# A change to a kernel

A Trainium2 kernel in raw Bass. Each change is traced through the code before it is run; then its result is given, and at the end why.

## The inputs

From the reference program:

~~~python
kernel_name = 'mk_gnn_resnorm_d4_gnn_r16_7b1b7b'
~~~

The reference program's inputs, by name, type and shape:

~~~text
x: float32 [3125, 128]
src: int32 [100000]
dst: int32 [100000]
edge_attr_16: float32 [100000, 16]
edge_type_9: int32 [100000]
L0_gnn_W0: float32 [128, 256]
L0_gnn_b0: float32 [256]
L0_gnn_W1: float32 [256, 256]
L0_gnn_b1: float32 [256]
L0_gnn_W2: float32 [256, 128]
L0_gnn_b2: float32 [128]
L1_gnn_W_msg: float32 [2, 256, 256]
L1_gnn_b_msg: float32 [2, 256]
L1_gnn_W_ih: float32 [2, 384, 256]
L1_gnn_W_hh: float32 [2, 384, 128]
L1_gnn_b_ih: float32 [2, 384]
L1_gnn_b_hh: float32 [2, 384]
L2_gnn_W_msg: float32 [128, 128]
L2_gnn_b_msg: float32 [128]
L2_gnn_edge_embed: float32 [9, 128]
L2_gnn_W_ih: float32 [384, 128]
L2_gnn_W_hh: float32 [384, 128]
L2_gnn_b_ih: float32 [384]
L2_gnn_b_hh: float32 [384]
L3_gnn_Wq: float32 [128, 128]
L3_gnn_bq: float32 [128]
L3_gnn_Wk: float32 [128, 128]
L3_gnn_bk: float32 [128]
L3_gnn_Wv: float32 [128, 128]
L3_gnn_bv: float32 [128]
L3_gnn_We: float32 [16, 128]
L3_gnn_Wskip: float32 [128, 128]
L3_gnn_bskip: float32 [128]
L3_gnn_Wbeta: float32 [384, 1]
~~~

## The kernel

This version passes the check below. Parts that the changes do not touch are left out, as marked.

~~~python
from contextlib import ExitStack
import concourse.bass as bass
import concourse.mybir as mybir
import numpy as np
ALU = mybir.AluOpType
ACT = mybir.ActivationFunctionType
AX = mybir.AxisListType
F32, BF16, F16 = mybir.dt.float32, mybir.dt.bfloat16, mybir.dt.float16
I32, U8 = mybir.dt.int32, mybir.dt.uint8
P = 128
N, E, D = 3125, 100000, 128
NTYPE = 9
DE = 16
W = 112
NB = -(-N // W)
NP = NB * W
LASTROWS = N - (NB - 1) * W
BPC = 4
CH = BPC * W
NCH = NP // CH
ECOLS = -(-E // P)
ETAIL = E - (P - 1) * ECOLS
TG = 4
GE = TG * P
NG = P * ECOLS // GE + NB
REC = 20
R_SRC, R_DSTI, R_DSTC, R_TYPE = 16, 17, 18, 19
NO_SRC, NO_TYPE, NO_DST = float(W + 3), 100.0, 1e4
CENTER = NP // 2
MAGIC = 1.5 * 2.0 ** 23
HEADS, HD = 4, 32
QW = D + HEADS * DE + HEADS
MW = D + HEADS
EPS_LN = 1e-5
# ... lines 35 to 37 left out
NBIAS = 23
class Progress:
    def __init__(self, sem):
        self.sem, self.n = sem, 0
    def mark(self, ins):
        self.n += 1
        ins.then_inc(self.sem, 1)
        return (self.sem, self.n)
class Slot:
    def __init__(self, sem):
        self.sem, self.n = sem, 0
    def mark(self, ins):
        self.n += 16
        ins.then_inc(self.sem, 16)
        return (self.sem, self.n)
NOT_YET = "not issued yet"
def need(engine, *tokens):
    for t in tokens:
        if t is not None:
            assert t is not NOT_YET, "the producer comes later in the program"
            engine.wait_ge(t[0], t[1])
class Ctx:
    def __init__(self, nc, ctx, io):
        self.nc, self.ctx, self.io = nc, ctx, io
        self.pe, self.dve, self.act, self.pool, self.sp = nc.tensor, nc.vector, nc.scalar, nc.gpsimd, nc.sync
        self.PE, self.DVE, self.ACT, self.POOL = (
            Progress(ctx.enter_context(nc.semaphore(n))) for n in ("pe_done", "dve_done", "act_done", "pool_done"))
    def slot(self, name):
        return Slot(self.ctx.enter_context(self.nc.semaphore(name)))
    def dram(self, name, shape, dt):
        return self.nc.dram_tensor(name, shape, dt, kind="Internal").ap()
def edge_rows(ap, cols=1):
    whole = ap[0:(P - 1) * ECOLS * cols].rearrange("(p j) -> p j", j=ECOLS * cols)
    tail = ap[(P - 1) * ECOLS * cols:E * cols].rearrange("(p j) -> p j", p=1)
    return [(0, 112, whole[0:112, :]), (112, P - 1, whole[112:P - 1, :]), (P - 1, P, tail)]
def sort_edges(c, bins, flags):
    nc, sp, act, dve, pool, pe = c.nc, c.sp, c.act, c.dve, c.pool, c.pe
    with ExitStack() as st:
        def sb(name, shape, dt=F32):
            return st.enter_context(nc.sbuf_tensor(name, shape, dt))
        rec = sb("rec", [P, ECOLS, REC])
        fill = sb("fill", [P, NG * TG, REC])
        EC = 98
# ... lines 81 to 90 left out
        tot = st.enter_context(nc.psum_tensor("tot", [P, NB], F32))
        pre = st.enter_context(nc.psum_tensor("pre", [P, NB], F32))
# ... lines 93 to 181 left out
        flags["ready"] = c.DVE.mark(dve.tensor_copy(flags["lasti"][:, :], last[0:1, :]))
# ... lines 183 to 209 left out
SPANS = [(0, 2), (2, 4), (4, 6), (6, NCH)]
ALL_SPANS = (1 << len(SPANS)) - 1
FIRST = 1 << len(SPANS)
def build_counts(c, recs, flags, at, t_recs, lastslot):
    nc, sp, act, dve, pool, pe = c.nc, c.sp, c.act, c.dve, c.pool, c.pe
    ND, NS = 3, 3
    with ExitStack() as st:
        def sb(name, shape, dt=F32):
            return st.enter_context(nc.sbuf_tensor(name, shape, dt))
# ... lines 219 to 222 left out
        ident = sb("ident_b", [P, P], BF16)
        ones = sb("ones_s", [P, P])
        in_span, touched = sb("in_span", [P, NG, TG]), sb("touched", [P, NG])
        code, codei = sb("code", [1, NG]), sb("codei", [1, NG], I32)
        src1 = sb("src1", [P, NS, TG, P], BF16)
        dst1 = sb("dst1", [P, ND, TG, NP], BF16)
        acc = sb("acc", [P, NP])
        lastg = sb("lastg", [P, NG])
        zeros = sb("zeros", [P, CH], BF16)
        junk = sb("junk", [P, max(GE, NG)])
        lastrun = sb("lastrun", [P, NG])
        seen = sb("seen", [P, NG])
        marker = sb("marker", [1, NG + 1])
        ps = st.enter_context(nc.psum_tensor("ps_cnt", [P, NCH, 512], F32))
        psT = st.enter_context(nc.psum_tensor("psT", [P, 1024], BF16))
        touched_ps = ps[:, 0, 0:NG]
        s_at = c.slot("s_at")
        t_ones = c.DVE.mark(dve.memset(ones[:, :], 1.0))
        t_zero = c.DVE.mark(dve.memset(zeros[:, :], 0.0))
        t_mark = c.DVE.mark(dve.memset(marker[:, :], 0.0))
        t_code = c.DVE.mark(dve.memset(code[:, :], 0.0))
        c.POOL.mark(pool.iota(iota_w[:, :], [[1, W]], base=0, channel_multiplier=0, allow_small_or_imprecise_dtypes=True))
        c.POOL.mark(pool.iota(iota_t[:, :], [[1, NTYPE]], base=0, channel_multiplier=0, allow_small_or_imprecise_dtypes=True))
        c.POOL.mark(pool.iota(iota_n[:, :], [[1, NP]], base=-CENTER, channel_multiplier=0, allow_small_or_imprecise_dtypes=True))
        c.POOL.mark(pool.iota(order[:, :, :], [[1, TG], [TG, P]], base=1, channel_multiplier=0, allow_small_or_imprecise_dtypes=True))
        c.POOL.mark(pool.iota(gbase[:, :], [[GE, NG]], base=0, channel_multiplier=0, allow_small_or_imprecise_dtypes=True))
        c.POOL.mark(pool.memset(src1[:, :, :, :], 0.0))
        t = c.POOL.mark(pool.memset(ident[:, :], 0.0))
        need(pool, t)
        t_cst = c.POOL.mark(pool.affine_select(out=ident[:, :], in_=ident[:, :], compare_op=ALU.not_equal, fill=1.0,
                                               base=0, pattern=[[-1, P]], channel_multiplier=1))
        need(dve, t_cst, t_recs)
        need(pe, t_cst, t_ones)
        need(act, t_mark)
        need(sp, flags["ready"])
        targets = recs[:, :, :, R_DSTC]
        t_touched = None
        for s, (c0, c1) in enumerate(SPANS):
            need(dve, t_touched)
            t = c.DVE.mark(dve.tensor_scalar(in_span[:, :, :], targets, float(c0 * CH - CENTER), None, ALU.is_ge))
            need(dve, t)
            t = c.DVE.mark(dve.scalar_tensor_tensor(out=in_span[:, :, :], in0=targets, scalar=float(c1 * CH - CENTER),
                                                    in1=in_span[:, :, :], op0=ALU.is_lt, op1=ALU.mult))
            need(dve, t)
            t = c.DVE.mark(dve.tensor_reduce(touched[:, :], in_span[:, :, :], AX.X, ALU.max))
            need(pe, t)
            t = c.PE.mark(pe.matmul(touched_ps, ones[:, :], touched[:, :], start=True, stop=True))
            need(dve, t)
            t_touched = c.DVE.mark(dve.tensor_scalar(seen[:, :], touched_ps, 0.0, float(1 << s), ALU.is_gt, ALU.mult))
            need(dve, t_touched, t_code)
            t_code = c.DVE.mark(dve.tensor_tensor(code[:, :], code[:, :], seen[0:1, :], ALU.add))
        t = c.DVE.mark(dve.tensor_scalar(lastg[0:1, :], flags["same"][0:1, :], -float(FIRST), float(FIRST), ALU.mult, ALU.add))
        need(dve, t)
        t = c.DVE.mark(dve.tensor_tensor(code[:, :], code[:, :], lastg[0:1, :], ALU.add))
        need(dve, t)
        t_code = c.DVE.mark(dve.tensor_copy(codei[:, :], code[:, :]))
        need(pe, t_code, t_touched, t_zero)
        need(dve, t_code)
        t_hot, t_src, t_used, t_order, t_at, t_evac = ([NOT_YET] * NG for _ in range(6))
        def flag(engine, tile, g, top):
            return engine.value_load(tile[0:1, g:g + 1], min_val=0, max_val=top)
        def targets_one_hot(g, c0, c1):
            for t in range(TG):
                dve.tensor_scalar(dst1[:, g % ND, t, c0 * CH:c1 * CH], iota_n[:, c0 * CH:c1 * CH],
                                  recs[:, g, t, R_DSTC:R_DSTC + 1], None, ALU.is_equal)
        def add_products(g, c0, c1):
            for t in range(TG):
                for ch in range(c0, c1):
                    pe.matmul(ps[:, ch, 0:CH], src1[:, g % NS, t, :], dst1[:, g % ND, t, ch * CH:(ch + 1) * CH],
                              start=False, stop=True, skip_group_check=True)
        def one_hots(g):
            spans = codes["dve"]
            if g + 1 < NG:
                codes["dve"] = flag(dve, codei, g + 1, FIRST + ALL_SPANS)
            free = t_used[g - ND] if g >= ND else None
            for s, (c0, c1) in enumerate(SPANS):
                with dve.If((spans >> s) & 1):
                    need(dve, free)
                    targets_one_hot(g, c0, c1)
            need(dve, free)
            dve.tensor_tensor(src1[:, g % NS, :, 0:W], iota_w[:, :].unsqueeze(1).to_broadcast([P, TG, W]),
                              recs[:, g, :, R_SRC:R_SRC + 1].to_broadcast([P, TG, W]), ALU.is_equal)
            t_hot[g] = c.DVE.mark(dve.tensor_tensor(src1[:, g % NS, :, W:W + NTYPE], iota_t[:, :].unsqueeze(1).to_broadcast([P, TG, NTYPE]),
                                                    recs[:, g, :, R_TYPE:R_TYPE + 1].to_broadcast([P, TG, NTYPE]), ALU.is_equal))
        def products(g):
            spans = codes["pe"]
            if g + 1 < NG:
                codes["pe"] = flag(pe, codei, g + 1, FIRST + ALL_SPANS)
            with pe.If(spans >= FIRST):
                need(pe, t_evac[g - 1] if g else None)
                for ch in range(NCH):
                    pe.matmul(ps[:, ch, 0:CH], ident[:, :], zeros[:, :], start=True, stop=True, skip_group_check=True)
            for s, (c0, c1) in enumerate(SPANS):
                with pe.If((spans >> s) & 1):
                    need(pe, t_hot[g])
                    add_products(g, c0, c1)
            need(pe, t_hot[g], t_order[g - 1] if g else None)
            for t in range(TG):
                tr = pe.transpose(psT[:, t * P:(t + 1) * P], src1[:, g % NS, t, :], ident[:, :])
            t_used[g] = c.PE.mark(tr)
        def evacuate(g):
            is_last = codes["act"]
            if g + 1 < NG:
                codes["act"] = flag(act, flags["lasti"], g + 1, 1)
            need(act, t_used[g])
            with act.If(is_last):
                need(act, t_at[g - 1] if g else None)
                for ch in range(NCH):
                    act.activation(acc[:, ch * CH:(ch + 1) * CH], ps[:, ch, 0:CH], ACT.Copy)
            t_evac[g] = c.ACT.mark(act.activation(marker[:, g + 1:g + 2], marker[:, 0:1], ACT.Copy))
            b = flag(sp, flags["blki"], g, NB - 1)
            is_last = flag(sp, flags["lasti"], g, 1)
            need(sp, t_evac[g])
            t_at[g] = s_at.mark(sp.dma_start(at[bass.ds(b * P, P), :], acc[:, :], cond=is_last))
        def last_slots(g):
            need(dve, t_used[g])
            t_order[g] = c.DVE.mark(dve.tensor_tensor_reduce(
                junk[:, 0:GE], psT[:, 0:GE], order[:, :, :].rearrange("p t k -> p (t k)"), 1.0, 0.0, ALU.mult, ALU.max, lastg[:, g:g + 1]))
        codes = {"dve": flag(dve, codei, 0, FIRST + ALL_SPANS), "pe": flag(pe, codei, 0, FIRST + ALL_SPANS),
                 "act": flag(act, flags["lasti"], 0, 1)}
        one_hots(0)
        one_hots(1)
        for g in range(NG):
# ... lines 346 to 349 left out
            products(g)
            evacuate(g)
        last_slots(NG - 1)
        need(dve, t_order[-1])
        t = c.DVE.mark(dve.tensor_scalar(seen[:, :], lastg[:, :], 0.0, None, ALU.is_gt))
        need(dve, t)
        t = c.DVE.mark(dve.tensor_tensor(seen[:, :], seen[:, :], gbase[:, :], ALU.mult))
        need(dve, t)
        t = c.DVE.mark(dve.tensor_tensor(lastg[:, :], lastg[:, :], seen[:, :], ALU.add))
        need(dve, t)
        t_run = c.DVE.mark(dve.tensor_tensor_scan(lastrun[:, :], flags["same"][:, :], lastg[:, :], 0.0, ALU.mult, ALU.max))
        need(dve, t_run)
        t_sel = c.DVE.mark(dve.tensor_tensor(lastrun[:, :], lastrun[:, :], flags["last"][:, :], ALU.mult))
        need(dve, t_sel)
        for b in range(NB):
            t = c.DVE.mark(dve.scalar_tensor_tensor(out=junk[:, 0:NG], in0=flags["blk"][:, :], scalar=float(b), in1=lastrun[:, :],
                                                    op0=ALU.is_equal, op1=ALU.mult))
            need(dve, t)
            t = c.DVE.mark(dve.tensor_reduce(lastslot["f"][:, b:b + 1], junk[:, 0:NG], AX.X, ALU.max))
            need(dve, t)
        t = c.DVE.mark(dve.tensor_scalar(lastslot["f"][:, :], lastslot["f"][:, :], -1.0, 0.0, ALU.add, ALU.max))
        need(dve, t)
        lastslot["ready"] = c.DVE.mark(dve.tensor_copy(lastslot["i"][:, :], lastslot["f"][:, :]))
        need(dve, lastslot["ready"])
        return [t_at[-1]]
def layers(c, at, t_at, x3_out):
    nc, sp, act, dve, pool, pe, io = c.nc, c.sp, c.act, c.dve, c.pool, c.pe, c.io
    NRING = 3
    with ExitStack() as st:
        def sb(name, shape, dt=F32):
            return st.enter_context(nc.sbuf_tensor(name, shape, dt))
        ps = st.enter_context(nc.psum_tensor("ps", [P, 8, 512], F32))
        ring = sb("ring", [P, NRING, NP])
        resT, degT, zT, hT = (sb(n, [P, NP]) for n in ("resT", "degT", "zT", "hT"))
        dinvT = x3_out
        wideT = sb("wideT", [P, 2, NP])
        xn = sb("xn", [P, NB, 2 * D])
        tmp = sb("tmp", [P, 2, 6, CH])
        dinvn = sb("dinvn", [P, NB])
        ident, ones, mean_w = sb("ident", [P, P]), sb("ones", [P, P]), sb("mean_w", [P, P])
        eps = sb("eps", [P, 1])
        bias = sb("bias", [P, NBIAS])
        gbias = sb("gbias", [P, 3, 4])
        w0, w1, w2 = sb("w0", [P, 2 * D]), sb("w1", [P, 2, 2 * D]), sb("w2", [P, 2, D])
        l1_msg, l1_ih, l1_hh = sb("l1_msg", [P, 2, 2, 2 * D]), sb("l1_ih", [P, 2, 2, 3 * D]), sb("l1_hh", [P, 2, 3 * D])
        l2_msg, l2_ih, l2_hh = sb("l2_msg", [P, D]), sb("l2_ih", [P, 3 * D]), sb("l2_hh", [P, 3 * D])
        rowb = sb("rowb", [1, 5 * D])
        s_w, s_x, s_types, s_emb = c.slot("s_w"), c.slot("s_x"), c.slot("s_types"), c.slot("s_emb")
        s_ring = [c.slot(f"s_ring{i}") for i in range(NRING)]
        for out, in_ in ((w0[:, :], io["w0"]), (w1[:, :, :], io["w1"].rearrange("(k p) n -> p k n", p=P)),
                         (w2[:, :, :], io["w2"].rearrange("(k p) n -> p k n", p=P)),
                         (l1_hh[:, :, :], io["l1_hh"].rearrange("t p n -> p t n")),
                         (l2_msg[:, :], io["l2_msg"]), (l2_ih[:, :], io["l2_ih"]), (l2_hh[:, :], io["l2_hh"]),
                         (bias[:, :], io["bias"]), (rowb[:, :], io["rowb"])):
            s_w.mark(act.dma_start(out, in_))
        for t in range(2):
            s_w.mark(act.dma_start(l1_msg[:, t, :, :], io["l1_msg"][t, :, :].rearrange("(k p) n -> p k n", p=P)))
            t_w = s_w.mark(act.dma_start(l1_ih[:, t, :, :], io["l1_ih"][t, :, :].rearrange("(k p) n -> p k n", p=P)))
        xin = xn[:, :, 0:D]
        t0 = c.DVE.mark(dve.memset(xn[:, NB - 1, :], 0.0))
        t1 = c.DVE.mark(dve.memset(ones[:, :], 1.0))
        t2 = c.DVE.mark(dve.memset(mean_w[:, :], 1.0 / D))
        t2 = c.DVE.mark(dve.memset(eps[:, :], EPS_LN))
        t3 = c.POOL.mark(pool.memset(ident[:, :], 0.0))
        need(pool, t3)
        t_ident = c.POOL.mark(pool.affine_select(out=ident[:, :], in_=ident[:, :], compare_op=ALU.not_equal, fill=1.0,
                                                 base=0, pattern=[[-1, P]], channel_multiplier=1))
        need(act, t0)
        s_x.mark(act.dma_start(xin[0:W, 0:NB - 1, :], io["x"][0:(NB - 1) * W, :].rearrange("(b p) f -> p b f", p=W)))
        t_x = s_x.mark(act.dma_start(xin[0:LASTROWS, NB - 1, :], io["x"][(NB - 1) * W:N, :]))
        HB = NB // 2
        need(sp, *t_at)
        for b in range(NB):
            r = (b % HB) * NTYPE
            t_ty = s_types.mark(sp.dma_start(ring[r:r + NTYPE, b // HB, :], at[b * P + W:b * P + W + NTYPE, :]))
        KT = HB * NTYPE
        bank_free = [None] * 8
        need(pe, t_ty, t1, t_ident, t_x, t_w)
        need(dve, t_w, t_x)
        need(act, t1, t2, t_w)
        def cols(ch):
            return slice(ch * CH, (ch + 1) * CH)
        def block_cols(b):
            return slice(b * W, (b + 1) * W)
        t_deg = []
        for ch in range(NCH):
            for h in range(2):
                mm = pe.matmul(ps[:, ch, 0:CH], ones[0:KT, :], ring[0:KT, h, cols(ch)], start=(h == 0), stop=(h == 1))
            t = c.PE.mark(mm)
            need(act, t)
            bank_free[ch] = c.ACT.mark(act.activation(degT[:, cols(ch)], ps[:, ch, 0:CH], ACT.Copy))
            t_deg.append(bank_free[ch])
        for b in range(NB):
            for h in range(2):
                mm = pe.matmul(ps[0:W, 7, b:b + 1], ring[0:KT, h, block_cols(b)], ones[0:KT, 0:1], start=(h == 0), stop=(h == 1))
        t_degn = c.PE.mark(mm)
        ring_free = [t_degn] * NRING
        def one_over_root(out, in_, *tokens):
            need(dve, *tokens)
            t = c.DVE.mark(dve.tensor_scalar(out, in_, 1.0, None, ALU.add))
            need(act, t)
            t = c.ACT.mark(act.activation(out, out, ACT.Sqrt))
            need(dve, t)
            return c.DVE.mark(dve.reciprocal(out, out))
        t_dinvn = bank_free[7] = one_over_root(dinvn[0:W, :], ps[0:W, 7, 0:NB], t_degn)
        t_dinv = [one_over_root(dinvT[:, cols(ch)], degT[:, cols(ch)], t_deg[ch]) for ch in range(NCH)]
        t_res = []
        for ch in range(NCH):
            need(pe, bank_free[ch])
            for b in range(ch * BPC, (ch + 1) * BPC):
                mm = pe.transpose(ps[:, ch, (b % BPC) * W:(b % BPC + 1) * W], xin[0:W, b, :], ident[0:W, 0:W])
            t = c.PE.mark(mm)
            need(act, t)
            bank_free[ch] = c.ACT.mark(act.activation(resT[:, cols(ch)], ps[:, ch, 0:CH], ACT.Copy))
            t_res.append(bank_free[ch])
        need(dve, t_res[-1], t_dinvn)
        t = c.DVE.mark(dve.tensor_tensor(xin[0:W, :, :], xin[0:W, :, :], dinvn[0:W, :].unsqueeze(2).to_broadcast([W, NB, D]), ALU.mult))
        t_xn = [t] * NB
        state = {"block": 0}
        def times_counts(f0, rows, t_xn, self_loops=False):
            for ch in range(NCH):
                need(pe, bank_free[ch])
            for b in range(NB):
                r = state["block"] % NRING
                state["block"] += 1
                need(sp, ring_free[r])
                t = s_ring[r].mark(sp.dma_start(ring[:, r, :], at[b * P:(b + 1) * P, :]))
                need(pe, t, t_xn[b])
                for ch in range(NCH):
                    mm = pe.matmul(ps[:, ch, 0:CH], xn[0:rows, b, f0:f0 + D], ring[0:rows, r, cols(ch)],
                                   start=(b == 0), stop=(b == NB - 1))
                ring_free[r] = c.PE.mark(mm)
                if b == NB - 2 and self_loops:
                    need(pe, t_xn[NB - 1])
                    for i in range(NB):
                        pe.matmul(ps[:, i // BPC, (i % BPC) * W:(i % BPC + 1) * W], xn[0:W, i, f0:f0 + D], ident[0:W, 0:W],
                                  start=False, stop=False, skip_group_check=True)
            return [ring_free[r]] * NCH
        bank_turn = {"n": 0}
        def next_bank():
            bank_turn["n"] = (bank_turn["n"] + 1) % 8
            need(pe, bank_free[bank_turn["n"]])
            return bank_turn["n"]
        def to_nodes(srcs, weights, width, t_src, evac, bias_row=None, rows_free=None):
            out = []
            for b in range(NB):
                k7 = next_bank()
                need(pe, *t_src[b // BPC])
                if bias_row is not None:
                    pe.matmul(ps[0:W, k7, 0:width], ones[0:1, 0:W], bias_row, start=True, stop=False)
                for k, (s, w) in enumerate(zip(srcs, weights)):
                    mm = pe.matmul(ps[0:W, k7, 0:width], s[:, block_cols(b)], w, start=(k == 0 and bias_row is None),
                                   stop=(k == len(srcs) - 1))
                t = c.PE.mark(mm)
                bank_free[k7] = evac(k7, b, t)
                out.append(bank_free[k7])
            return out
        def norm(y, out, t_y):
            res = []
            for ch in range(NCH):
# ... lines 510 to 527 left out
                res.append(t_tmp[ch % 2])
            return res
        t_tmp = [None, None]
        t_ps = times_counts(0, W, t_xn, self_loops=True)
        t_z = []
        for ch in range(NCH):
            need(dve, t_ps[ch], t_dinv[ch])
            bank_free[ch] = c.DVE.mark(dve.tensor_tensor(zT[:, cols(ch)], ps[:, ch, 0:CH], dinvT[:, cols(ch)], ALU.mult))
            t_z.append(bank_free[ch])
        t_wide = []
        for ch in range(NCH):
            for half in range(2):
                k7 = next_bank()
                need(pe, t_z[ch])
                t = c.PE.mark(pe.matmul(ps[:, k7, 0:CH], w0[:, half * D:(half + 1) * D], zT[:, cols(ch)], start=True, stop=True))
                need(act, t)
                bank_free[k7] = c.ACT.mark(act.activation(wideT[:, half, cols(ch)], ps[:, k7, 0:CH], ACT.Relu,
                                                          bias=bias[:, B_L0_0 + half:B_L0_0 + half + 1]))
            t_wide.append((bank_free[k7],))
        def scaled(width):
            def evac(k7, b, t):
                need(dve, t)
                return c.DVE.mark(dve.tensor_scalar(xn[0:W, b, 0:width], ps[0:W, k7, 0:width], dinvn[0:W, b:b + 1], None, ALU.mult))
            return evac
        t_xn = to_nodes([wideT[:, 0, :], wideT[:, 1, :]], [w1[:, 0, :], w1[:, 1, :]], 2 * D, t_wide, scaled(2 * D))
        t_wide = [None] * NCH
        for half in range(2):
            t_ps = times_counts(half * D, W, t_xn, self_loops=True)
            for ch in range(NCH):
                need(dve, t_ps[ch])
                t = bank_free[ch] = c.DVE.mark(dve.tensor_tensor(wideT[:, half, cols(ch)], ps[:, ch, 0:CH], dinvT[:, cols(ch)], ALU.mult))
                need(act, t)
                t = c.ACT.mark(act.activation(wideT[:, half, cols(ch)], wideT[:, half, cols(ch)], ACT.Relu,
                                              bias=bias[:, B_L0_1 + half:B_L0_1 + half + 1]))
                t_wide[ch] = (t,)
        t_xn = to_nodes([wideT[:, 0, :], wideT[:, 1, :]], [w2[:, 0, :], w2[:, 1, :]], D, t_wide, scaled(D))
        t_ps = times_counts(0, W, t_xn, self_loops=True)
        t_y = []
        for ch in range(NCH):
            need(dve, t_ps[ch])
            t = bank_free[ch] = c.DVE.mark(dve.tensor_tensor(zT[:, cols(ch)], ps[:, ch, 0:CH], dinvT[:, cols(ch)], ALU.mult))
            need(dve, t)
            t_y.append(c.DVE.mark(dve.scalar_tensor_tensor(out=zT[:, cols(ch)], in0=zT[:, cols(ch)], scalar=bias[:, B_L0_2:B_L0_2 + 1],
                                                           in1=resT[:, cols(ch)], op0=ALU.add, op1=ALU.add)))
        t_res = norm(zT, resT, t_y)
        for k, b0 in enumerate((B_L1, B_L1 + 6, B_L2)):
            t = c.DVE.mark(dve.tensor_tensor(gbias[:, k, 0:2], bias[:, b0:b0 + 2], bias[:, b0 + 3:b0 + 5], ALU.add))
            need(dve, t)
            t = c.DVE.mark(dve.tensor_scalar(gbias[:, k, 2:3], gbias[:, k, 1:2], -1.0, None, ALU.mult))
        t_gb = t
        need(act, t_gb)
        def gru(k, b0, ins, w_ih, w_hh, h, out, t_in, masked):
            res = []
            for ch in range(NCH):
# ... lines 582 to 615 left out
        for step in range(2):
            for ch in range(NCH):
                k7 = next_bank()
                need(pe, t_h[ch])
                for b in range(ch * BPC, (ch + 1) * BPC):
                    mm = pe.transpose(ps[0:W, k7, (b % BPC) * P:(b % BPC + 1) * P], h[:, block_cols(b)], ident[:, :])
                t = c.PE.mark(mm)
                need(act, t)
                bank_free[k7] = c.ACT.mark(act.activation(xn[0:W, ch * BPC:(ch + 1) * BPC, 0:D],
                                                          ps[0:W, k7, :].rearrange("p (b f) -> p b f", f=D), ACT.Copy))
                for b in range(BPC):
                    t_xn[ch * BPC + b] = bank_free[k7]
            t_ps = times_counts(0, W, t_xn)
            t_z = []
            for ch in range(NCH):
                need(act, t_ps[ch])
                bank_free[ch] = c.ACT.mark(act.activation(zT[:, cols(ch)], ps[:, ch, 0:CH], ACT.Copy))
                t_z.append(bank_free[ch])
            t_agg = []
            for ch in range(NCH):
                dh = tmp[:, ch % 2, 5, :]
                need(dve, t_h[ch], t_agg[ch - 2][0] if ch >= 2 else None)
                t_dh = c.DVE.mark(dve.tensor_tensor(dh, h[:, cols(ch)], degT[:, cols(ch)], ALU.mult))
                for half in range(2):
# ... lines 640 to 655 left out
        for ch in range(NCH):
            need(dve, t_h[ch])
            t_y.append(c.DVE.mark(dve.tensor_tensor(zT[:, cols(ch)], hT[:, cols(ch)], resT[:, cols(ch)], ALU.add)))
        t_res = norm(zT, resT, t_y)
        need(act, t_ps[0])
        for b in range(NB):
            t_emb = s_emb.mark(act.dma_start(xn[W:W + NTYPE, b, 0:D], io["emb"]))
        def plain(k7, b, t):
            need(dve, t)
            return c.DVE.mark(dve.tensor_copy(xn[0:W, b, 0:D], ps[0:W, k7, 0:D]))
        t_xn = to_nodes([resT], [l2_msg[:, :]], D, [(t,) for t in t_res], plain, bias_row=rowb[0:1, 4 * D:5 * D])
        need(pe, t_emb)
        t_ps = times_counts(0, W + NTYPE, t_xn)
        t_z = []
        for ch in range(NCH):
            need(act, t_ps[ch])
            bank_free[ch] = c.ACT.mark(act.activation(zT[:, cols(ch)], ps[:, ch, 0:CH], ACT.Copy))
            t_z.append((bank_free[ch],))
        t_h = gru(2, B_L2, [zT], [l2_ih[:, :]], l2_hh[:, :], resT, hT, t_z, False)
        t_y = []
        for ch in range(NCH):
            need(dve, t_h[ch])
            t_y.append(c.DVE.mark(dve.tensor_tensor(zT[:, cols(ch)], hT[:, cols(ch)], resT[:, cols(ch)], ALU.add)))
        t_x3 = norm(zT, x3_out, t_y)
        return t_x3
def attention(c, recs, load_records, bins, flags, lastslot, x3T, t_x3, out):
    nc, sp, act, dve, pool, pe, io = c.nc, c.sp, c.act, c.dve, c.pool, c.pe, c.io
# ... lines 683 to 685 left out
    with ExitStack() as st:
        def sb(name, shape, dt=F32, where=None):
            return (where or st).enter_context(nc.sbuf_tensor(name, shape, dt))
        xs, x3n = sb("xs", [P, NB, D]), sb("x3n", [P, NB, D])
        wb = sb("wb", [P, 3, D])
        ident = sb("ident4", [P, P])
# ... lines 692 to 697 left out
        t_ident = c.POOL.mark(pool.affine_select(out=ident[:, :], in_=ident[:, :], compare_op=ALU.not_equal, fill=1.0,
                                                 base=0, pattern=[[-1, P]], channel_multiplier=1))
        t_iota = c.POOL.mark(pool.iota(iota_w[:, :], [[1, W]], base=0, channel_multiplier=0, allow_small_or_imprecise_dtypes=True))
        t_eps = c.DVE.mark(dve.memset(eps[:, :], EPS_LN))
        with ExitStack() as st2:
# ... lines 703 to 710 left out
            ps = st2.enter_context(nc.psum_tensor("ps4", [P, 8, 512], F32))
# ... lines 712 to 747 left out
            def q_feature_major(ch):
                need(pe, bank_free[5])
                t = c.PE.mark(pe.matmul(ps[:, 5, 0:CH], w4[:, 0:D], x3T[:, ch * CH:(ch + 1) * CH], start=True, stop=True))
                need(act, t, t_prodq[ch - 2] if ch >= 2 else None)
                bank_free[5] = t_qT[ch] = c.ACT.mark(act.activation(qT[:, ch % 2, :], ps[:, 5, 0:CH], ACT.Identity, bias=bq[:, 0:1]))
            def q_times_we(ch):
                bank = 6 + ch % 2
                need(pe, t_qT[ch], bank_free[bank])
                for i in range(BPC):
                    mm = pe.matmul(ps[0:W, bank, i * HEADS * DE:(i + 1) * HEADS * DE], qT[:, ch % 2, i * W:(i + 1) * W], we4[:, :], start=True, stop=True)
                t_prodq[ch] = c.PE.mark(mm)
                need(act, t_prodq[ch])
                bank_free[bank] = t_q[ch] = c.ACT.mark(act.activation(
                    qn[0:W, ch * BPC:(ch + 1) * BPC, D:D + HEADS * DE],
                    ps[0:W, bank, 0:BPC * HEADS * DE].rearrange("p (b f) -> p b f", b=BPC), ACT.Copy, scale=scale))
# ... lines 763 to 800 left out
        NKV, NQ, NS = 4, 3, 4
        with ExitStack() as st2:
# ... lines 803 to 810 left out
            psT = st2.enter_context(nc.psum_tensor("psT4", [P, 2, 512], F32))
            psQ = st2.enter_context(nc.psum_tensor("psQ", [P, 2, -(-TG // 2), 512], F32))
            psO = st2.enter_context(nc.psum_tensor("psO", [P, 2, 512], F32))
# ... lines 814 to 822 left out
            def sources(g):
                need(dve, t_sum[g - NS] if g >= NS else None)
                t_src1[g] = c.DVE.mark(dve.tensor_tensor(src1[:, g % NS, :, :], iota_w[:, :].unsqueeze(1).to_broadcast([P, TG, W]),
                                                         recs[:, g, :, R_SRC:R_SRC + 1].to_broadcast([P, TG, W]), ALU.is_equal))
            def fetch(g):
                need(pool, t_msgs[g - NKV] if g >= NKV else None)
                for t in range(TG):
                    t_kv[g] = s_g[g % NKV].mark(pool.indirect_dma_start(
                        kv[:, g % NKV, t, :], None, kv_d,
                        bass.IndirectOffsetOnAxis(ap=recs[:, g, t, R_DSTI:R_DSTI + 1].bitcast(mybir.dt.uint32), axis=0)))
                b = sp.value_load(flags["blki"][0:1, g:g + 1], min_val=0, max_val=NB - 1)
                need(sp, t_Q[g - NQ] if g >= NQ else None)
                t_qb[g] = s_qb[g % NQ].mark(sp.dma_start(qb[0:W, g % NQ, :], q_d[bass.ds(b * W, W), :]))
            def turn(g):
                need(pe, t_src1[g], t_srcT[g - 2] if g >= 2 else None)
                for t in range(TG):
                    mm = pe.transpose(psT[0:W, g % 2, t * P:(t + 1) * P], src1[:, g % NS, t, :], ident[:, :])
                t_T[g] = c.PE.mark(mm)
                need(act, t_T[g], t_Q[g - 3] if g >= 3 else None)
                t_srcT[g] = c.ACT.mark(act.activation(srcT[0:W, g % 3, :], psT[0:W, g % 2, 0:GE], ACT.Copy))
            def spread(g):
                need(pe, t_srcT[g], t_qb[g], t_prod[g - 2] if g >= 2 else None)
                for t in range(TG):
                    mm = pe.matmul(psQ[:, g % 2, t // 2, (t % 2) * 256:(t % 2) * 256 + QW], srcT[0:W, g % 3, t * P:(t + 1) * P],
                                   qb[0:W, g % NQ, :], start=True, stop=True)
                t_Q[g] = c.PE.mark(mm)
# ... lines 849 to 913 left out
        NPIECE = 4
        BPP = NB // NPIECE
# ... lines 916 to 976 left out
def build(nc, io, out):
    with ExitStack() as ctx:
        c = Ctx(nc, ctx, io)
        def sb(name, shape, dt=F32):
            return ctx.enter_context(nc.sbuf_tensor(name, shape, dt))
        bins = c.dram("bins", (NG * GE, REC), F32)
        at = c.dram("at", (NB * P, NP), F32)
        lastslot = {"f": sb("lastslot_f", [P, NB]), "i": sb("lastslot_i", [P, NB], I32)}
        flags = {k: sb("group_" + k, [P, NG]) for k in ("blk", "same", "last")}
        flags["blki"], flags["lasti"] = sb("group_blki", [1, NG], I32), sb("group_lasti", [1, NG], I32)
        s_recs = c.slot("s_recs")
        def load_records(recs):
            return s_recs.mark(c.sp.dma_start(recs[:, :, :, :].rearrange("p g t r -> p g (t r)"),
                                              bins.rearrange("(g p t) r -> p g (t r)", p=P, t=TG)))
        t_scattered = sort_edges(c, bins, flags)
        need(c.sp, t_scattered)
        nc.all_engine_barrier()
        with nc.sbuf_tensor("recs", [P, NG, TG, REC], F32) as recs:
            t_at = build_counts(c, recs, flags, at, load_records(recs), lastslot)
            need(c.sp, *t_at)
            nc.all_engine_barrier()
        x3T = sb("x3T", [P, NP])
        t_x3 = layers(c, at, t_at, x3T)
        nc.all_engine_barrier()
        with nc.sbuf_tensor("recs4", [P, NG, TG, REC], F32) as recs:
            attention(c, recs, lambda: load_records(recs), bins, flags, lastslot, x3T, t_x3, out)
def kernel(**inputs):
    import concourse.bacc as bacc
    from concourse.bass_utils import run_bass_kernel_spmd
    nc = bacc.Bacc("TRN2", target_bir_lowering=False, num_devices=1)
    arrays, io = {}, {}
    for name, a in laid_out(inputs).items():
        arrays["in_" + name] = a
        io[name] = nc.dram_tensor("in_" + name, a.shape, mybir.dt.from_np(a.dtype), kind="ExternalInput").ap()
    out = nc.dram_tensor("out", (N, D), F32, kind="ExternalOutput").ap()
    build(nc, io, out)
    return run_bass_kernel_spmd(nc, [arrays], core_ids=[0]).results[0]["out"]
# ... lines 1014 to 1037 left out
~~~

## The check

Each version is built for the chip and then run in the instruction-level simulator with its race detector on. The run must end, and the outputs must be finite and agree with the reference within bounds. A version can fail by a data race, a semaphore race, a deadlock, NaN or inf, wrong values, a read of memory that it has not written, or a refusal by the build. The simulator fills memory that was never written with NaN and refuses most reads of bytes that still belong to an earlier tile. The race detector takes semaphore waits and drains, with what follows from them, as order. Queue order serves between TensorE's matmuls and transposes, except in the row-tile case below; on another engine it does not order a compute instruction's write after an earlier compute instruction's read, whatever the distance. It also counts as data races, when nothing orders them, two engines on one PSUM bank and 32-partition quadrant, reads included; two matmuls from different row tiles of one tiling mode into one bank and quadrant; and two Pool instructions in which different Q7 cores both read or both write the same 16 partitions, the cores being counted from each operand's start partition. A wait on an engine's compute instruction covers its earlier compute instructions. Most reads of SBUF or PSUM bytes last written under another tensor's name are refused, padding included.

## Change 1, to the kernel above

~~~diff
--- before.py
+++ after.py
@@ -232,13 +232,16 @@
         junk = sb("junk", [P, max(GE, NG)])
         lastrun = sb("lastrun", [P, NG])
         seen = sb("seen", [P, NG])
-        marker = sb("marker", [1, NG + 1])
+        marker, marker2, marker3 = sb("marker", [1, NG + 1]), sb("marker2", [1, NG]), sb("marker3", [1, NG])
+        hi, lo = sb("hi", [P, NP], BF16), sb("lo", [P, NP], BF16)
+        peak = sb("peak", [P, NP], BF16)
         ps = st.enter_context(nc.psum_tensor("ps_cnt", [P, NCH, 512], F32))
         psT = st.enter_context(nc.psum_tensor("psT", [P, 1024], BF16))
         touched_ps = ps[:, 0, 0:NG]
         s_at = c.slot("s_at")
         t_ones = c.DVE.mark(dve.memset(ones[:, :], 1.0))
         t_zero = c.DVE.mark(dve.memset(zeros[:, :], 0.0))
+        t_peak = c.DVE.mark(dve.memset(peak[:, :], 0.0))
         t_mark = c.DVE.mark(dve.memset(marker[:, :], 0.0))
         t_code = c.DVE.mark(dve.memset(code[:, :], 0.0))
         c.POOL.mark(pool.iota(iota_w[:, :], [[1, W]], base=0, channel_multiplier=0, allow_small_or_imprecise_dtypes=True))
@@ -254,6 +257,7 @@
         need(dve, t_cst, t_recs)
         need(pe, t_cst, t_ones)
         need(act, t_mark)
+        need(pool, t_peak, flags["ready"])
         need(sp, flags["ready"])
         targets = recs[:, :, :, R_DSTC]
         t_touched = None
@@ -278,7 +282,7 @@
         t_code = c.DVE.mark(dve.tensor_copy(codei[:, :], code[:, :]))
         need(pe, t_code, t_touched, t_zero)
         need(dve, t_code)
-        t_hot, t_src, t_used, t_order, t_at, t_evac = ([NOT_YET] * NG for _ in range(6))
+        t_hot, t_used, t_order, t_at, t_evac, t_hi, t_lo = ([NOT_YET] * NG for _ in range(7))
         def flag(engine, tile, g, top):
             return engine.value_load(tile[0:1, g:g + 1], min_val=0, max_val=top)
         def targets_one_hot(g, c0, c1):
@@ -326,20 +330,33 @@
                 codes["act"] = flag(act, flags["lasti"], g + 1, 1)
             need(act, t_used[g])
             with act.If(is_last):
-                need(act, t_at[g - 1] if g else None)
+                need(act, t_lo[g - 1] if g else None)
                 for ch in range(NCH):
                     act.activation(acc[:, ch * CH:(ch + 1) * CH], ps[:, ch, 0:CH], ACT.Copy)
             t_evac[g] = c.ACT.mark(act.activation(marker[:, g + 1:g + 2], marker[:, 0:1], ACT.Copy))
+            with act.If(is_last):
+                need(act, t_evac[g], t_at[g - 1] if g else None)
+                act.activation(hi[:, :], acc[:, :], ACT.Copy)
+            t_hi[g] = c.ACT.mark(act.activation(marker2[:, g:g + 1], marker[:, 0:1], ACT.Copy))
+            is_last = codes["pool"]
+            if g + 1 < NG:
+                codes["pool"] = flag(pool, flags["lasti"], g + 1, 1)
+            with pool.If(is_last):
+                need(pool, t_hi[g], *((t_at[g - 1], t_lo[g - 1]) if g else ()))
+                pool.tensor_tensor(lo[:, :], acc[:, :], hi[:, :], ALU.subtract)
+                pool.tensor_tensor(peak[:, :], peak[:, :], hi[:, :], ALU.max)
+            t_lo[g] = c.POOL.mark(pool.memset(marker3[:, g:g + 1], 0.0))
             b = flag(sp, flags["blki"], g, NB - 1)
             is_last = flag(sp, flags["lasti"], g, 1)
-            need(sp, t_evac[g])
-            t_at[g] = s_at.mark(sp.dma_start(at[bass.ds(b * P, P), :], acc[:, :], cond=is_last))
+            need(sp, t_hi[g], t_lo[g])
+            s_at.mark(sp.dma_start(at[0, bass.ds(b * P, P), :], hi[:, :], cond=is_last))
+            t_at[g] = s_at.mark(sp.dma_start(at[1, bass.ds(b * P, P), :], lo[:, :], cond=is_last))
         def last_slots(g):
             need(dve, t_used[g])
             t_order[g] = c.DVE.mark(dve.tensor_tensor_reduce(
                 junk[:, 0:GE], psT[:, 0:GE], order[:, :, :].rearrange("p t k -> p (t k)"), 1.0, 0.0, ALU.mult, ALU.max, lastg[:, g:g + 1]))
         codes = {"dve": flag(dve, codei, 0, FIRST + ALL_SPANS), "pe": flag(pe, codei, 0, FIRST + ALL_SPANS),
-                 "act": flag(act, flags["lasti"], 0, 1)}
+                 "act": flag(act, flags["lasti"], 0, 1), "pool": flag(pool, flags["lasti"], 0, 1)}
         one_hots(0)
         one_hots(1)
         for g in range(NG):
@@ -350,6 +367,17 @@
             products(g)
             evacuate(g)
         last_slots(NG - 1)
+        need(dve, t_lo[-1], t_used[-1])
+        t = c.DVE.mark(dve.tensor_reduce(junk[:, 0:1], peak[:, :], AX.X, ALU.max))
+        need(dve, t)
+        t = c.DVE.mark(dve.tensor_scalar(junk[:, 1:2], junk[:, 0:1], 256.0, None, ALU.is_ge))
+        need(pe, t, t_evac[-1])
+        t = c.PE.mark(pe.matmul(ps[:, 0, 0:1], ones[:, :], junk[:, 1:2], start=True, stop=True))
+        need(dve, t, t_order[-1])
+        t = c.DVE.mark(dve.tensor_scalar(marker3[0:1, 0:1], ps[0:1, 0, 0:1], 0.0, None, ALU.is_gt))
+        need(dve, t)
+        flags["big_ready"] = t = c.DVE.mark(dve.tensor_copy(flags["big"][:, :], marker3[0:1, 0:1]))
+        need(dve, t)
         need(dve, t_order[-1])
         t = c.DVE.mark(dve.tensor_scalar(seen[:, :], lastg[:, :], 0.0, None, ALU.is_gt))
         need(dve, t)
@@ -372,21 +400,24 @@
         lastslot["ready"] = c.DVE.mark(dve.tensor_copy(lastslot["i"][:, :], lastslot["f"][:, :]))
         need(dve, lastslot["ready"])
         return [t_at[-1]]
-def layers(c, at, t_at, x3_out):
+def layers(c, at, t_at, flags, x3_out):
     nc, sp, act, dve, pool, pe, io = c.nc, c.sp, c.act, c.dve, c.pool, c.pe, c.io
-    NRING = 3
+    NRING, NLO = 3, 2
     with ExitStack() as st:
         def sb(name, shape, dt=F32):
             return st.enter_context(nc.sbuf_tensor(name, shape, dt))
         ps = st.enter_context(nc.psum_tensor("ps", [P, 8, 512], F32))
-        ring = sb("ring", [P, NRING, NP])
+        ring = sb("ring", [P, NRING, NP], BF16)
+        ring_lo = sb("ring_lo", [P, NLO, NP], BF16)
         resT, degT, zT, hT = (sb(n, [P, NP]) for n in ("resT", "degT", "zT", "hT"))
         dinvT = x3_out
         wideT = sb("wideT", [P, 2, NP])
-        xn = sb("xn", [P, NB, 2 * D])
+        xn = sb("xn", [P, NB, D])
+        xp = sb("xp", [P, 3, NB, D], BF16)
         tmp = sb("tmp", [P, 2, 6, CH])
         dinvn = sb("dinvn", [P, NB])
         ident, ones, mean_w = sb("ident", [P, P]), sb("ones", [P, P]), sb("mean_w", [P, P])
+        ident_h, ones_h = sb("ident_h", [P, P], BF16), sb("ones_h", [P, P], BF16)
         eps = sb("eps", [P, 1])
         bias = sb("bias", [P, NBIAS])
         gbias = sb("gbias", [P, 3, 4])
@@ -396,6 +427,10 @@
         rowb = sb("rowb", [1, 5 * D])
         s_w, s_x, s_types, s_emb = c.slot("s_w"), c.slot("s_x"), c.slot("s_types"), c.slot("s_emb")
         s_ring = [c.slot(f"s_ring{i}") for i in range(NRING)]
+        s_lo = [c.slot(f"s_ring_lo{i}") for i in range(NLO)]
+        need(pe, flags["big_ready"])
+        need(sp, flags["big_ready"])
+        big = {e: e.value_load(flags["big"][0:1, 0:1], min_val=0, max_val=1) for e in (pe, sp)}
         for out, in_ in ((w0[:, :], io["w0"]), (w1[:, :, :], io["w1"].rearrange("(k p) n -> p k n", p=P)),
                          (w2[:, :, :], io["w2"].rearrange("(k p) n -> p k n", p=P)),
                          (l1_hh[:, :, :], io["l1_hh"].rearrange("t p n -> p t n")),
@@ -405,15 +440,18 @@
         for t in range(2):
             s_w.mark(act.dma_start(l1_msg[:, t, :, :], io["l1_msg"][t, :, :].rearrange("(k p) n -> p k n", p=P)))
             t_w = s_w.mark(act.dma_start(l1_ih[:, t, :, :], io["l1_ih"][t, :, :].rearrange("(k p) n -> p k n", p=P)))
-        xin = xn[:, :, 0:D]
+        xin = xn
         t0 = c.DVE.mark(dve.memset(xn[:, NB - 1, :], 0.0))
-        t1 = c.DVE.mark(dve.memset(ones[:, :], 1.0))
+        c.DVE.mark(dve.memset(ones[:, :], 1.0))
+        t1 = c.DVE.mark(dve.memset(ones_h[:, :], 1.0))
         t2 = c.DVE.mark(dve.memset(mean_w[:, :], 1.0 / D))
         t2 = c.DVE.mark(dve.memset(eps[:, :], EPS_LN))
         t3 = c.POOL.mark(pool.memset(ident[:, :], 0.0))
         need(pool, t3)
         t_ident = c.POOL.mark(pool.affine_select(out=ident[:, :], in_=ident[:, :], compare_op=ALU.not_equal, fill=1.0,
                                                  base=0, pattern=[[-1, P]], channel_multiplier=1))
+        need(pool, t_ident)
+        t_ident = c.POOL.mark(pool.tensor_copy(ident_h[:, :], ident[:, :]))
         need(act, t0)
         s_x.mark(act.dma_start(xin[0:W, 0:NB - 1, :], io["x"][0:(NB - 1) * W, :].rearrange("(b p) f -> p b f", p=W)))
         t_x = s_x.mark(act.dma_start(xin[0:LASTROWS, NB - 1, :], io["x"][(NB - 1) * W:N, :]))
@@ -421,7 +459,8 @@
         need(sp, *t_at)
         for b in range(NB):
             r = (b % HB) * NTYPE
-            t_ty = s_types.mark(sp.dma_start(ring[r:r + NTYPE, b // HB, :], at[b * P + W:b * P + W + NTYPE, :]))
+            for plane, tile in enumerate((ring, ring_lo)):
+                t_ty = s_types.mark(sp.dma_start(tile[r:r + NTYPE, b // HB, :], at[plane, b * P + W:b * P + W + NTYPE, :]))
         KT = HB * NTYPE
         bank_free = [None] * 8
         need(pe, t_ty, t1, t_ident, t_x, t_w)
@@ -431,19 +470,20 @@
             return slice(ch * CH, (ch + 1) * CH)
         def block_cols(b):
             return slice(b * W, (b + 1) * W)
+        type_tiles = [(tile, h) for tile in (ring, ring_lo) for h in range(2)]
         t_deg = []
         for ch in range(NCH):
-            for h in range(2):
-                mm = pe.matmul(ps[:, ch, 0:CH], ones[0:KT, :], ring[0:KT, h, cols(ch)], start=(h == 0), stop=(h == 1))
+            for i, (tile, h) in enumerate(type_tiles):
+                mm = pe.matmul(ps[:, ch, 0:CH], ones_h[0:KT, :], tile[0:KT, h, cols(ch)], start=(i == 0), stop=(i == 3))
             t = c.PE.mark(mm)
             need(act, t)
             bank_free[ch] = c.ACT.mark(act.activation(degT[:, cols(ch)], ps[:, ch, 0:CH], ACT.Copy))
             t_deg.append(bank_free[ch])
         for b in range(NB):
-            for h in range(2):
-                mm = pe.matmul(ps[0:W, 7, b:b + 1], ring[0:KT, h, block_cols(b)], ones[0:KT, 0:1], start=(h == 0), stop=(h == 1))
+            for i, (tile, h) in enumerate(type_tiles):
+                mm = pe.matmul(ps[0:W, 7, b:b + 1], tile[0:KT, h, block_cols(b)], ones_h[0:KT, 0:1], start=(i == 0), stop=(i == 3))
         t_degn = c.PE.mark(mm)
-        ring_free = [t_degn] * NRING
+        ring_free, lo_free = [t_degn] * NRING, [t_degn] * NLO
         def one_over_root(out, in_, *tokens):
             need(dve, *tokens)
             t = c.DVE.mark(dve.tensor_scalar(out, in_, 1.0, None, ALU.add))
@@ -465,25 +505,64 @@
         need(dve, t_res[-1], t_dinvn)
         t = c.DVE.mark(dve.tensor_tensor(xin[0:W, :, :], xin[0:W, :, :], dinvn[0:W, :].unsqueeze(2).to_broadcast([W, NB, D]), ALU.mult))
         t_xn = [t] * NB
-        state = {"block": 0}
-        def times_counts(f0, rows, t_xn, self_loops=False):
+        state = {"block": 0, "parts_free": None}
+        def split(rows, t_xn):
+            out = []
+            for k in range(NCH):
+                bs = slice(k * BPC, (k + 1) * BPC)
+                x, parts = xn[0:rows, bs, :], [xp[0:rows, i, bs, :] for i in range(3)]
+                for i in range(3):
+                    if i == 0:
+                        need(act, state["parts_free"], *t_xn[bs])
+                        need(dve, state["parts_free"])
+                    if i < 2:
+                        need(act, t if i else None)
+                        t = c.ACT.mark(act.activation(parts[i], x, ACT.Copy))
+                        need(dve, t)
+                        t = c.DVE.mark(dve.tensor_tensor(x, x, parts[i], ALU.subtract))
+                    else:
+                        need(dve, t)
+                        t = c.DVE.mark(dve.tensor_copy(parts[i], x))
+                out += [t] * BPC
+            return out
+        def times_counts(rows, t_xn, self_loops=False):
+            t_xn = split(rows, t_xn)
             for ch in range(NCH):
                 need(pe, bank_free[ch])
             for b in range(NB):
-                r = state["block"] % NRING
+                r, rl = state["block"] % NRING, state["block"] % NLO
                 state["block"] += 1
                 need(sp, ring_free[r])
-                t = s_ring[r].mark(sp.dma_start(ring[:, r, :], at[b * P:(b + 1) * P, :]))
+                t = s_ring[r].mark(sp.dma_start(ring[:, r, :], at[0, b * P:(b + 1) * P, :]))
+                need(sp, lo_free[rl])
+                t_lo = s_lo[rl].mark(sp.dma_start(ring_lo[:, rl, :], at[1, b * P:(b + 1) * P, :], cond=big[sp]))
                 need(pe, t, t_xn[b])
-                for ch in range(NCH):
-                    mm = pe.matmul(ps[:, ch, 0:CH], xn[0:rows, b, f0:f0 + D], ring[0:rows, r, cols(ch)],
-                                   start=(b == 0), stop=(b == NB - 1))
-                ring_free[r] = c.PE.mark(mm)
+                def hi_products():
+                    for i in range(3):
+                        for ch in range(NCH):
+                            mm = pe.matmul(ps[:, ch, 0:CH], xp[0:rows, i, b, :], ring[0:rows, r, cols(ch)],
+                                           start=(b == 0 and i == 0), stop=(b == NB - 1 and i == 2))
+                    return mm
+                if b < NB - 1:
+                    hi_products()
                 if b == NB - 2 and self_loops:
                     need(pe, t_xn[NB - 1])
                     for i in range(NB):
-                        pe.matmul(ps[:, i // BPC, (i % BPC) * W:(i % BPC + 1) * W], xn[0:W, i, f0:f0 + D], ident[0:W, 0:W],
-                                  start=False, stop=False, skip_group_check=True)
+                        for part in range(3):
+                            pe.matmul(ps[:, i // BPC, (i % BPC) * W:(i % BPC + 1) * W], xp[0:W, part, i, :], ident_h[0:W, 0:W],
+                                      start=False, stop=False, skip_group_check=True)
+                with pe.If(big[pe]):
+                    need(pe, t_lo)
+                    for i in range(3):
+                        for ch in range(NCH):
+                            pe.matmul(ps[:, ch, 0:CH], xp[0:rows, i, b, :], ring_lo[0:rows, rl, cols(ch)],
+                                      start=False, stop=False, skip_group_check=True)
+                if b == NB - 1:
+                    mm = hi_products()
+                else:
+                    mm = pe.matmul(ps[:, NCH, 0:1], ident_h[:, :], ident_h[:, 0:1], start=True, stop=True)
+                ring_free[r] = lo_free[rl] = c.PE.mark(mm)
+            state["parts_free"] = ring_free[r]
             return [ring_free[r]] * NCH
         bank_turn = {"n": 0}
         def next_bank():
@@ -528,7 +607,7 @@
                 res.append(t_tmp[ch % 2])
             return res
         t_tmp = [None, None]
-        t_ps = times_counts(0, W, t_xn, self_loops=True)
+        t_ps = times_counts(W, t_xn, self_loops=True)
         t_z = []
         for ch in range(NCH):
             need(dve, t_ps[ch], t_dinv[ch])
@@ -549,19 +628,20 @@
                 need(dve, t)
                 return c.DVE.mark(dve.tensor_scalar(xn[0:W, b, 0:width], ps[0:W, k7, 0:width], dinvn[0:W, b:b + 1], None, ALU.mult))
             return evac
-        t_xn = to_nodes([wideT[:, 0, :], wideT[:, 1, :]], [w1[:, 0, :], w1[:, 1, :]], 2 * D, t_wide, scaled(2 * D))
-        t_wide = [None] * NCH
+        t_in, t_wide = t_wide, [None] * NCH
         for half in range(2):
-            t_ps = times_counts(half * D, W, t_xn, self_loops=True)
+            f, result = slice(half * D, (half + 1) * D), (hT, wideT[:, 0, :])[half]
+            t_xn = to_nodes([wideT[:, 0, :], wideT[:, 1, :]], [w1[:, 0, f], w1[:, 1, f]], D, t_in, scaled(D))
+            t_ps = times_counts(W, t_xn, self_loops=True)
             for ch in range(NCH):
                 need(dve, t_ps[ch])
-                t = bank_free[ch] = c.DVE.mark(dve.tensor_tensor(wideT[:, half, cols(ch)], ps[:, ch, 0:CH], dinvT[:, cols(ch)], ALU.mult))
+                t = bank_free[ch] = c.DVE.mark(dve.tensor_tensor(result[:, cols(ch)], ps[:, ch, 0:CH], dinvT[:, cols(ch)], ALU.mult))
                 need(act, t)
-                t = c.ACT.mark(act.activation(wideT[:, half, cols(ch)], wideT[:, half, cols(ch)], ACT.Relu,
+                t = c.ACT.mark(act.activation(result[:, cols(ch)], result[:, cols(ch)], ACT.Relu,
                                               bias=bias[:, B_L0_1 + half:B_L0_1 + half + 1]))
                 t_wide[ch] = (t,)
-        t_xn = to_nodes([wideT[:, 0, :], wideT[:, 1, :]], [w2[:, 0, :], w2[:, 1, :]], D, t_wide, scaled(D))
-        t_ps = times_counts(0, W, t_xn, self_loops=True)
+        t_xn = to_nodes([hT, wideT[:, 0, :]], [w2[:, 0, :], w2[:, 1, :]], D, t_wide, scaled(D))
+        t_ps = times_counts(W, t_xn, self_loops=True)
         t_y = []
         for ch in range(NCH):
             need(dve, t_ps[ch])
@@ -625,7 +705,7 @@
                                                           ps[0:W, k7, :].rearrange("p (b f) -> p b f", f=D), ACT.Copy))
                 for b in range(BPC):
                     t_xn[ch * BPC + b] = bank_free[k7]
-            t_ps = times_counts(0, W, t_xn)
+            t_ps = times_counts(W, t_xn)
             t_z = []
             for ch in range(NCH):
                 need(act, t_ps[ch])
@@ -665,7 +745,7 @@
             return c.DVE.mark(dve.tensor_copy(xn[0:W, b, 0:D], ps[0:W, k7, 0:D]))
         t_xn = to_nodes([resT], [l2_msg[:, :]], D, [(t,) for t in t_res], plain, bias_row=rowb[0:1, 4 * D:5 * D])
         need(pe, t_emb)
-        t_ps = times_counts(0, W + NTYPE, t_xn)
+        t_ps = times_counts(W + NTYPE, t_xn)
         t_z = []
         for ch in range(NCH):
             need(act, t_ps[ch])
@@ -980,10 +1060,11 @@
         def sb(name, shape, dt=F32):
             return ctx.enter_context(nc.sbuf_tensor(name, shape, dt))
         bins = c.dram("bins", (NG * GE, REC), F32)
-        at = c.dram("at", (NB * P, NP), F32)
+        at = c.dram("at", (2, NB * P, NP), BF16)
         lastslot = {"f": sb("lastslot_f", [P, NB]), "i": sb("lastslot_i", [P, NB], I32)}
         flags = {k: sb("group_" + k, [P, NG]) for k in ("blk", "same", "last")}
         flags["blki"], flags["lasti"] = sb("group_blki", [1, NG], I32), sb("group_lasti", [1, NG], I32)
+        flags["big"] = sb("counts_big", [1, 1], I32)
         s_recs = c.slot("s_recs")
         def load_records(recs):
             return s_recs.mark(c.sp.dma_start(recs[:, :, :, :].rearrange("p g t r -> p g (t r)"),
@@ -996,7 +1077,7 @@
             need(c.sp, *t_at)
             nc.all_engine_barrier()
         x3T = sb("x3T", [P, NP])
-        t_x3 = layers(c, at, t_at, x3T)
+        t_x3 = layers(c, at, t_at, flags, x3T)
         nc.all_engine_barrier()
         with nc.sbuf_tensor("recs4", [P, NG, TG, REC], F32) as recs:
             attention(c, recs, lambda: load_records(recs), bins, flags, lastslot, x3T, t_x3, out)
~~~

### Trace

1. The diff in order.
 - `build_counts` tiles: `marker2`, `marker3`, `hi`, `lo`, `peak` (bf16).
 - `t_peak` memset, and `need(pool, t_peak, flags["ready"])`.
 - Token lists gain `t_hi`, `t_lo`.
 - `evacuate`: ACT writes `hi`, Pool writes `lo` and `peak`, SP issues two conditional DMAs on `s_at`.
 - After the loop: the peak goes through bank 0 into `flags["big"]`.
 - `layers` tiles: bf16 `ring`, `ring_lo`, `xn` halved, `xp`, `ident_h`, `ones_h`; slots `s_lo`; `big` loaded on PE and SP.
 - Types are loaded from both planes; the degree matmuls take four tiles.
 - `split` is new. `times_counts` uses `xp`, has an If on `big`, and a dummy matmul in bank 7.
 - Layer 1 goes half by half through `hT` and `wideT[:, 0, :]`.
 - The later calls drop `f0`; `at` becomes two bf16 planes.

2. Space in `build_counts`. NG = 100096 // 512 + 28 = 223. Bytes per partition: recs 71360, dst1 75264, src1 3072, acc 12544, in_span 3568, zeros 896, junk 2048, ones 512, ident 256, hi+lo+peak 18816, ten NG rows 8924, flags 4460, lastslot and big 228. That is 201948. The declarations of the iotas are omitted. With 2-byte `iota_n` and `order` they add about 7.8 KB, near 209.7 KB against about 212,800. The dtypes are not printed, so this stays a small doubt.

3. Space in `layers`: ring 18816, ring_lo 12544, four maps 50176, x3T 12544, wideT 25088, xn 14336, xp 21504, tmp 21504. That is 176512; about 31 KB of weights, constants and flags stays below the limit.

4. Can `acc`, `hi`, `lo` or `peak` race? At g=0 ACT writes acc and marks `t_evac`. The second If waits for it and writes hi, and `t_hi` follows. Pool waits for `t_hi`, then reads acc and hi. At g=1, ACT waits for `t_lo[0]` before acc and for `t_at[0]` (value 32) before hi. Pool waits for `t_at[0]` before lo, and for `t_lo[0]` before peak is read again. At g=222 the same tokens serve. Each Pool operand starts at partition 0, so core k stays on its own partitions. No gap.

5. `s_at` rises by 32 per group. A wait for 32·g needs every earlier increment, and group g's DMAs follow `t_hi[g]` and `t_lo[g]`. When g is a last group, those marks come after the wait, so a later increment cannot fill that count.

6. Tail. The `peak` reduce waits for `t_lo[-1]`, which covers all Pool work. PE waits for the comparison and for `t_evac[-1]`, so ACT has left bank 0. DVE waits for the product before reading bank 0, and its marker3 write comes after Pool's memsets. `flags["big"]` is allocated in `build`, so its name survives, and PE and SP wait for `big_ready`.

7. The low plane when `big` is 0. Is `ring_lo` read without data? The products sit under `pe.If(big[pe])`. The type rows load unconditionally, and both planes of those rows were stored at the blocks' last groups. With `big` 1, PE waits for `t_lo`, and the slot is released by `lo_free`, covering products on two slots.

8. Bank 7 takes the dummy `ps[:, NCH, 0:1]`, with NCH = 7, and no wait on `bank_free[7]` precedes it. In the first call DVE reads bank 7 in `one_over_root`, earlier on DVE than `split`'s marked copy, which PE awaits. After `to_nodes`, evacuations precede `split` on DVE. After the ACT transposes, `split`'s ACT mark covers them, DVE waits for it, and PE waits for DVE. The collision is closed by `need(pe, t, t_xn[b])`.

9. Accumulation. The first products have start at b=0, i=0 for each of banks 0 to 6. The self-loops at b=26 wait for chunk 6, and the last products at b=27 carry stop. The dummy starts bank 7 only, whose zero region leaves the others alone. Its operands are bf16 and fully written.

10. `split` by hand, chunk 0, rows 112. ACT waits for `parts_free` and `t_xn[0:4]` and writes part 0. DVE waits and subtracts in place. ACT waits and writes part 1, DVE subtracts, waits, and copies part 2. Chunk 6 is alike. `xn` is next overwritten after a PE product that itself waited for these tokens, so the write after the read is ordered. In layer 1, half 1 writes `wideT[:, 0, :]` only after `t_ps`, which is after `to_nodes` on PE.

11. The new reader of `xn` in the last call is the place where a consumer moved. The writer is `t_emb = s_emb.mark(act.dma_start(xn[W:W + NTYPE, b, 0:D], io["emb"]))`, 28 DMAs into partitions 112 to 120. The one wait for them is `need(pe, t_emb)`, with `s_emb` at 448. Before the change PE was the engine that read `xn` in `times_counts`. Now `times_counts(W + NTYPE, t_xn)` calls `split(121, t_xn)`, where ACT reads `xn[0:121, bs, :]` and DVE reads and rewrites it.

12. Does another wait reach those DMAs? ACT waits for `state["parts_free"]`, a PE mark of the previous products, and for `t_xn[bs]`, DVE marks from `plain`. Those follow PE matmuls in `to_nodes`, issued ahead of `need(pe, t_emb)`, so they carry no knowledge of `s_emb`. DVE waits for `state["parts_free"]`, ACT's marks and its own, none of which carries `s_emb`. ACT did issue the DMAs, but the Trainium skill's DMA page (DMA: Bandwidth & Descriptors) makes the completion semaphore the sign that data has landed; issue gives no such order. So for chunk 0, ACT's read of partitions 112 to 120 and DVE's in-place subtraction are unordered with the emb writes. PE's wait comes too late to help, since PE reads `xp`. This holds for every chunk and whatever the data is.

13. Could something fail earlier or otherwise? Rows 112 to 120 of `xn` outside block 27 were never written before emb, so an early read would also be a read of memory that it has not written; the missing order is the same fault and is what the detector reports on any schedule. The gru and norm bodies are partly left out and are not judged. The space doubt of step 2 ranks below. The forecast is a data race on `xn[W:W+NTYPE]` between the emb DMAs and `split`'s ACT and DVE accesses.

Verdict before the run: it fails with a data race (chance of passing: 4 in 100).

### Result

The version was refused by the build.

~~~text
AssertionError: tensor_tensor on nc.gpsimd: max with in0 dt.bfloat16, in1 dt.bfloat16 and out dt.bfloat16 has no Pool-engine datapath: with a floating-point out the Pool engine runs only pow, or add, subtract and mult on floating-point inputs (neuron-cc: NCC_IBIR766 "the Pool engine only supports pow/add/subtract/mult for float TensorTensor", or NCC_IXCG966 / NCC_IXCG083 when in0 is a 32- or 64-bit integer); use nc.vector.tensor_tensor
  line 1093, in kernel: build(nc, io, out)
  line 1076, in build: t_at = build_counts(c, recs, flags, at, load_records(recs), lastslot)
  line 368, in build_counts: evacuate(g)
  line 347, in evacuate: pool.tensor_tensor(peak[:, :], peak[:, :], hi[:, :], ALU.max)
~~~

## Trying a fix

The message refuses a `tensor_tensor` on `nc.gpsimd`: max with both inputs and out in bfloat16. With a floating-point out the Pool engine runs only pow, add, subtract and mult. The line is `pool.tensor_tensor(peak[:, :], peak[:, :], hi[:, :], ALU.max)`, added by the change in `evacuate`; the subtract before it was accepted. A repair that stays on Pool needs a permitted Pool operation that still reports every entry of at least 256. `peak` starts at 0 and counts are never negative, so a sum is never below the largest entry, rounding included; below 256 it is exact. A sum may set `big` needlessly, which is harmless because `lo` then holds zeros. Max on DVE would need another flag, token and If. Also mended: the unordered emb read of steps 11 and 12, and the unwaited rewrite of `junk`.

~~~diff
--- before.py
+++ after.py
@@ -345,5 +345,5 @@
                 need(pool, t_hi[g], *((t_at[g - 1], t_lo[g - 1]) if g else ()))
                 pool.tensor_tensor(lo[:, :], acc[:, :], hi[:, :], ALU.subtract)
-                pool.tensor_tensor(peak[:, :], peak[:, :], hi[:, :], ALU.max)
+                pool.tensor_tensor(peak[:, :], peak[:, :], hi[:, :], ALU.add)
             t_lo[g] = c.POOL.mark(pool.memset(marker3[:, g:g + 1], 0.0))
             b = flag(sp, flags["blki"], g, NB - 1)
@@ -368,5 +368,5 @@
             evacuate(g)
         last_slots(NG - 1)
-        need(dve, t_lo[-1], t_used[-1])
+        need(dve, t_lo[-1], t_used[-1], t_order[-1])
         t = c.DVE.mark(dve.tensor_reduce(junk[:, 0:1], peak[:, :], AX.X, ALU.max))
         need(dve, t)
@@ -745,5 +745,6 @@
             return c.DVE.mark(dve.tensor_copy(xn[0:W, b, 0:D], ps[0:W, k7, 0:D]))
         t_xn = to_nodes([resT], [l2_msg[:, :]], D, [(t,) for t in t_res], plain, bias_row=rowb[0:1, 4 * D:5 * D])
-        need(pe, t_emb)
+        need(act, t_emb)
+        need(dve, t_emb)
         t_ps = times_counts(W + NTYPE, t_xn)
         t_z = []
~~~

Add is among the permitted Pool operations, and the existing tokens order `peak` as before. ACT and DVE now wait for all 28 emb DMAs before `split` touches partitions 112 to 120, and PE inherits that order through `t_xn`. The waits name earlier work, so no deadlock arises. The build had not reached `layers`, so its space total, near 208 KB at most, and its left-out gru and norm bodies remain the main risk. Chance of passing: 77 in 100.

The patched version passed the check.

The run confirms that the build accepts the floating-point `ALU.add` on Pool and that this version passes the check; it was not run on a chip. The patch cures the refusal and gives up the exact peak: entries summed over the blocks may set `big` needlessly. The result does not say which value `big` had. `need(dve, t_emb)` adds no needed order, since DVE already waits for ACT. No run tested the emb or `junk` hunk alone.

## Why change 1 failed

The deciding rule comes from the message: a `tensor_tensor` on Pool is limited by its ALU operation together with its dtypes, whatever its waits are. The `ALU.subtract` into `lo` is on the permitted list. Before the change the printed Pool instructions of `build_counts` were iotas, memsets and an `affine_select`, so among the printed lines no Pool `tensor_tensor` was there to refuse. The threshold needs only a value that cannot fall below the largest entry.

On a chip. The build refuses this version, so no program exists and nothing reaches a chip.

The trace in hindsight. Step 4 asked whether `acc`, `hi`, `lo` or `peak` race, and closed with "No gap" on tokens and core partitions. It never asked whether Pool has the operation. The engine, `ALU.max` and the `BF16` declarations all stood in the printed code; only Pool's operation list was needed. Step 1 had already dropped the operation's name. Step 13 asked whether something could fail earlier or otherwise and did not find this refusal. Step 6 gave the wait of the `peak` reduce and passed over its write into `junk`, which `last_slots(NG - 1)` also writes and which had no wait for `t_order[-1]`. The patch adds that wait; no run shows whether the check needed it. The verdict was right that the version fails and wrong about how.

Steps 11 to 13 named a second fault: `split` reads `xn` on ACT and DVE while only PE waits for `t_emb`. The build stopped before `layers`, so the failing version never ran into it. The patched version makes ACT and DVE wait before `split`, and passes; no run shows that fault by itself.

To carry over. When a change adds a `tensor_tensor` on Pool, check its ALU operation together with the input and output dtypes before tracing its waits. By this message, with a floating-point output Pool runs only pow, add, subtract and mult on floating-point inputs. So `max` there is refused, while the floating-point subtract beside it, with F32 and BF16 inputs and a BF16 output, was accepted.
